# A change to a kernel

A Trainium2 kernel in raw Bass. Each change is traced through the code before it is run; then its result is given, and at the end why.

## The inputs

From the reference program:

~~~python
kernel_name = 'mk_hybrid_d1_jaxref_r4_47b1bc'
~~~

The reference program's inputs, by name, type and shape:

~~~text
L0_attn_a_x: float32 [16, 1024, 256]
L0_attn_a_Wqkv: float32 [256, 768]
L0_attn_a_Wproj: float32 [256, 256]
L0_attn_b_in_proj_w: float32 [1024, 256]
L0_attn_b_conv_w: float32 [512, 4]
L0_attn_b_conv_b: float32 [512]
L0_attn_b_x_proj_w: float32 [48, 512]
L0_attn_b_dt_proj_w: float32 [512, 16]
L0_attn_b_dt_proj_b: float32 [512]
L0_attn_b_A_log: float32 [512, 16]
L0_attn_b_D: float32 [512]
L0_attn_b_out_proj_w: float32 [256, 512]
L0_attn_b_mlp_w1: float32 [1024, 256]
L0_attn_b_mlp_w2: float32 [256, 1024]
L0_ffn_weight: float32 [256, 256]
L0_ffn_bias: float32 [256]
~~~

## The kernel

This version passes the check below. Parts that the changes do not touch are left out, as marked.

~~~python
import concourse.bass as bass
from concourse import mybir
from contextlib import ExitStack
F32 = mybir.dt.float32
BF16 = mybir.dt.bfloat16
U32 = mybir.dt.uint32
ALU = mybir.AluOpType
ACT = mybir.ActivationFunctionType
AX = mybir.AxisListType
P = 128
NB, T, C = 16, 1024, 256
NT = T // P
NC = C // P
TH = 512
NTH = T // TH
H, DH = 16, 16
HG = 4
NG = H // HG
VW = 32
PIECES = 3
RUNS = ((0, 3), (0, 2), (0, 1)), ((0, 3), (1, 3), (2, 3))
TERMS = sum(hi - lo for lo, hi in RUNS[0])
SR = DH * TERMS
DI, DS, DR, DC = 512, 16, 16, 4
ND = DI // P
# ... lines 26 to 34 left out
class Chain:
    def __init__(self, eng, sem):
        self.eng, self.sem, self.n = eng, sem, 0
    def did(self, ins):
        ins.then_inc(self.sem, 1)
        self.n += 1
        return self.n
    def wait(self, n=None):
        self.eng.wait_ge(self.sem, self.n if n is None else n)
# ... lines 44 to 65 stand in the diff
        def sb(name, shape, dt=F32):
            return ctx.enter_context(nc.sbuf_tensor(name, shape, dt))
        wqkv = sb("wqkv", [P, NC, 3 * C])
        wproj = sb("wproj", [P, NC, C])
        ipw = sb("ipw", [P, NC, 2 * DI])
        xpw = sb("xpw", [P, ND, 3 * 2 * DS + DR])
        dtw = sb("dtw", [DR, DI])
        opw = sb("opw", [P, ND, C])
        w1 = sb("w1", [P, NC, FF])
        w2 = sb("w2", [P, NF, C])
        wd = sb("wd", [P, NC, C])
        sel = sb("sel", [3 * 2 * DS, 2 * DS, P], BF16)
        identf = sb("identf", [P, P])
        identb = sb("identb", [P, P], BF16)
        mask1 = sb("mask1", [P, P], BF16)
        cosT = sb("cosT", [P, NT, DH])
        sinT = sb("sinT", [P, NT, DH])
        bias = sb("bias", [P, C])
        convw = sb("convw", [P, ND, DC])
        convb = sb("convb", [P, ND])
        dtb = sb("dtb", [P, ND])
        Aneg = sb("Aneg", [P, ND, DS])
        Dcol = sb("Dcol", [P, ND])
        mhalf = sb("mhalf", [P, NT])
        st6 = sb("st6", [P, NT, 6])
        mv = sb("mv", [P, NT, 2])
        ve = sb("ve", [P, NT])
# ... lines 93 to 100 stand in the diff
        sc = sb("sc", [P, NT // 2, 2 * NQB])
        rs = sb("rs", [P, NT // 2, 2 * NQB])
        X = sb("X", [P, NT, C])
        U = sb("U", [P, NT, C])
        XNT = sb("XNT", [P, NC, T])
        AW = 32784
        arena = sb("arena", [P, AW])
# ... lines 108 to 114 stand in the diff
        PT = [view(at, 2048).rearrange("p (s t) -> p s t", s=HG) for at in (20480, 22528, 29696)]
        OS = view(24576, 1024).rearrange("p (s t) -> p s t", s=2)
        T1 = view(26624, 1024).rearrange("p (s t) -> p s t", s=2)
        T2 = view(27648, 1024).rearrange("p (s t) -> p s t", s=2)
        QR = view(28672, 1024).rearrange("p (s t) -> p s t", s=2)
        R1 = view(29696, 1024).rearrange("p (s t) -> p s t", s=2)
        mp = view(28672, 2 * PIECES * P // 2, BF16)[0:HG * NT].rearrange("p (g n t) -> p g n t", g=2, n=PIECES)
        mr = view(29056, P)[0:HG * NT]
        Y = view(26624, 2048).rearrange("p (i c) -> p i c", i=NT)
# ... lines 124 to 132 left out
        XPW = DC - 1 + T
        XP = view(0, ND * XPW).rearrange("p (j t) -> p j t", j=ND)
        DTU = view(0, ND * T).rearrange("p (j t) -> p j t", j=ND)
        XC = view(4112, ND * T).rearrange("p (j t) -> p j t", j=ND)
        Z = view(8208, ND * T).rearrange("p (j t) -> p j t", j=ND)
        DT = view(12304, ND * T).rearrange("p (j t) -> p j t", j=ND)
        BB = view(16400, DS * TH).rearrange("p (s t) -> p s t", s=DS)
        CB = view(24592, 2 * SP2 * TH).rearrange("p (g s t) -> p g s t", g=2, s=SP2)
        DB = view(26640, 2 * SP2 * TH).rearrange("p (n s t) -> p n s t", n=2, s=SP2)
        two = [t.rearrange("p (n s t) -> p n s t", n=2, s=SP2)
               for t in (view(28688, 2 * SP2 * TH), XNT[:, :, :].rearrange("p c t -> p (c t)"))]
        HS = [two[0][:, 0], two[0][:, 1], two[1][:, 0], two[1][:, 1]]
        RM = [[view(at + C * i, C) for i in range(NT)] for at in (24592, 8192)]
        RM[1][0:NT // NTH] = [view(31248 + C * i, C) for i in range(NT // NTH)]
        SQ = [view(at, 2048).rearrange("p (i c) -> p i c", i=NT) for at in (26640, 14336)]
        TZ, TM = (view(at, 1024).rearrange("p (n t) -> p n t", n=2) for at in (28688, 13312))
        TC = view(24592, 4096).rearrange("p (j t) -> p j t", j=ND)
        DTR = view(16400, T)
        BR = view(17936, T)
        BCP = view(30736, T // 2, BF16)[0:3 * 2 * DS]
        DIAG = view(32272, ND * P).rearrange("p (j m) -> p j m", j=ND)
        HM = view(0, NF * T).rearrange("p (f t) -> p f t", f=NF)
        assert 30736 + 2048 <= AW
        PS = ctx.enter_context(nc.psum_tensor("PS", [P, 8, TH], F32))
        def bank(n):
            return PS[:, n, :]
        pcd = nc.dram_tensor("pieces_scratch", [2, H, PIECES, DH, T], BF16, kind="Internal").ap()
# ... lines 160 to 165 left out
        loads = [(wqkv[:, :, :], wqkv_in.rearrange("(c p) n -> p c n", p=P)),
# ... lines 167 to 178 left out
                 (identf[:, :], ident_in),
# ... lines 180 to 182 left out
        def quantize(own, rows, lanes):
            nb = rows // QB
            at = [own.n] * len(lanes)
            def blocks(t):
                return t.rearrange("p (n q) -> p n q", q=QB)
            def step(op):
                for n, lane in enumerate(lanes):
                    if at[n]:
                        own.wait(at[n])
                    at[n] = own.did(op(*lane))
# ... lines 193 to 210 left out
            for n, (scl, rcp, amx, v, h, a, src) in enumerate(lanes):
                own.wait(at[n])
                yield TT(v, a, src, ALU.min)
        with nc.Block() as block:
            @block.sync
            def _(sp):
                for dst, src in loads:
                    sp.dma_start(dst, src).then_inc(pre["load"], 16)
                sp.wait_ge(pre["load"], 16 * len(loads))
            @block.scalar
            def _(act):
# ... lines 222 to 224 left out
                nc.scalar.activation(wd[:, :, :], PS[:, 0, :].rearrange("p (c n) -> p c n", c=NC), ACT.Copy)
            @block.vector
            def _(dve):
                ch = Chain(dve, pre["dve"])
                dve.wait_ge(pre["load"], 16 * len(loads))
                nc.vector.tensor_copy(identb[:, :], identf[:, :])
                nc.vector.tensor_copy(mask1[:, :], mst[:, 0, :])
                nc.vector.tensor_copy(sel[:, :, :], stage[0:3 * 2 * DS])
                nc.vector.tensor_scalar(ipw[:, :, DI:], ipw[:, :, DI:], 0.5, None, ALU.mult)
                nc.vector.tensor_scalar(w1[:, :, :], w1[:, :, :], 0.5, None, ALU.mult)
# ... lines 235 to 240 stand in the diff
                    ch.link(ins)
                ch.did(nc.vector.tensor_tensor(wq.rearrange("p (n q) -> p n q", q=QB),
                                               pq[0].rearrange("p (n q) -> p n q", q=QB),
                                               wsc.unsqueeze(2).to_broadcast([P, 16, QB]), ALU.mult))
                dve.wait_ge(pre["act"], 1)
                nc.vector.tensor_scalar(Aneg[:, :, :], Aneg[:, :, :], -1.0, None, ALU.mult).then_inc(pre["pool"], 1)
            @block.tensor
            def _(pe):
                pe.wait_ge(pre["pool"], 1)
                for i in range(2):
                    for c in range(NC):
                        last = nc.tensor.transpose(PS[:, 0, c * C + i * P:c * C + (i + 1) * P],
                                                   wq[:, i * C + c * P:i * C + (c + 1) * P], identf[:, :])
                last.then_inc(pre["pe"], 1)
# ... lines 255 to 261 stand in the diff
        sem = {n: ctx.enter_context(nc.semaphore(n)) for n in names}
        nums = sorted(s.num for s in sem.values())
        assert nums == list(range(nums[0], nums[0] + len(nums)))
        def S(n):
# ... lines 266 to 290 stand in the diff
        NM = NJT * NSG
        def m_unit(n):
            jt, sg = divmod(n, NSG)
            th, j = divmod(jt, ND)
            return jt, th, j, sg
# ... lines 296 to 313 left out
        def before(which, n):
            return sum(which(k) for k in range(n))
# ... lines 316 to 330 left out
        def half(th):
            return slice(th * TH, (th + 1) * TH)
        def tiles(th):
            return slice(th * NT // NTH, (th + 1) * NT // NTH)
        def tile(i):
            return slice(i * P, (i + 1) * P)
# ... lines 337 to 340 left out
        def store_pieces(sp, tc):
            cols = slice(tc * 2 * P, (tc + 1) * 2 * P)
            sp.wait_ge(S("p3"), 2 * (tc + 1))
            for c in range(NC):
                heads = slice(c * H // NC, (c + 1) * H // NC)
                for n in range(PIECES):
                    sp.dma_start(pcd[0, heads, n, :, cols], PC[:, c, n, cols]).then_inc(S("pcd"), 16)
                    sp.dma_start(pcd[1, heads, PIECES - 1 - n, :, cols],
                                 PC[:, NC + c, n, cols]).then_inc(S("pcd"), 16)
        N_PCD = 16 * NC * 2 * PIECES
        def stack(sp, qk, heads, cols):
# ... lines 352 to 358 stand in the diff
        def ones_rows(sp, heads):
# ... lines 360 to 366 stand in the diff
            store_pieces(sp, 1)
            sp.wait_ge(S("pcd"), N_PCD * 2)
            if in_loop:
                sp.wait_ge(S("hm"), NF * NTH)
            ones_rows(sp, ALL)
            stack(sp, 1, ALL, half(0))
            store_pieces(sp, 2)
            store_pieces(sp, 3)
            sp.wait_ge(S("pcd"), N_PCD * NT // 2)
# ... lines 376 to 394 stand in the diff
            load_x(sp, next_b)
            front_transfers(sp, True)
            for p in range(NT // 2):
                sp.wait_ge(S("x1"), 3 * NT + 2 * (p + 1))
                sp.dma_start(ov[bass.ds(b, 1)].squeeze(0)[:, 2 * p:2 * p + 2, :], X[:, 2 * p:2 * p + 2, :])\
# ... lines 400 to 406 stand in the diff
        def front_power(pool):
            pool.wait_ge(S("fvar"), 1)
            nc.gpsimd.tensor_tensor(rstd[:, :], ve[:, :], mhalf[:, :], ALU.pow).then_inc(S("frstd"), 1)
        def front_pieces(pool, own, which):
            for i in which:
                pool.wait_ge(S("r1"), i + 1)
                r = R1[:, i % 2, :].rearrange("p (g t) -> p g t", g=2 * NC)
                own.link(nc.gpsimd.tensor_scalar(PC[:, :, 1, tile(i)], r, 1.0, 0.0, ALU.mult, ALU.add))
                nc.gpsimd.tensor_tensor(PC[:, :, 2, tile(i)], r, PC[:, :, 1, tile(i)], ALU.subtract)\
                  .then_inc(S("p3"), 1)
        def pool_program(pool):
# ... lines 418 to 422 left out
            def rms_power(k, th):
                r = rms[:, tiles(th)]
                pool.wait_ge(S("ms"), NT * k + NT // NTH * (th + 1))
                own.link(nc.gpsimd.tensor_scalar(r, ms[:, tiles(th)], 1.0 / C, RMS_EPS, ALU.mult, ALU.add))
                nc.gpsimd.tensor_tensor(r, r, mhalf[:, tiles(th)], ALU.pow).then_inc(S("rm"), 1)
            def quantized(f, k, th):
                pool.wait_ge(S("xn"), NT * k + NT // NTH * (th + 1))
                nc.gpsimd.tensor_tensor(X[:, tiles(th), :], X[:, tiles(th), :],
                                        bias[:, :].unsqueeze(1).to_broadcast([P, NT // NTH, C]), ALU.add)\
                  .then_inc(S("xb"), 1)
                for p in range(th * NT // 4, (th + 1) * NT // 4):
                    pool.wait_ge(S("q"), NT // 2 * f + p + 1)
                    nc.gpsimd.tensor_tensor(
                        quant_place(f, p, 0).rearrange("p (n q) -> p n q", q=QB),
# ... lines 437 to 443 stand in the diff
                    nc.gpsimd.affine_select(out=corner, in_=corner, pattern=[[0, HG], [1, P]],
                                            compare_op=ALU.is_ge, fill=0.0, base=0, channel_multiplier=-1)\
                      .then_inc(S("cut"), 1)
            layer_power(0, 0)
            layer_power(0, 1)
# ... lines 449 to 454 left out
            def times_kept_c(k):
                _, kth, _, ksg = m_unit(k)
# ... lines 457 to 462 left out
            for n in range(NM):
# ... lines 464 to 468 left out
                if sg == 2 and jt + 1 < NJT:
                    nth, nj = divmod(jt + 1, ND)
                    pool.wait_ge(S("dtl"), nth + 1)
                    pool.wait_ge(S("drl"), jt + 2)
                    nc.gpsimd.tensor_tensor(DT[:, nj, half(nth)], DT[:, nj, half(nth)], DTU[:, nj, half(nth)],
# ... lines 474 to 476 left out
                nc.gpsimd.tensor_tensor(DB[:, n % 2], DTU[:, j, half(th)].unsqueeze(1).to_broadcast([P, SP2, TH]),
# ... lines 478 to 487 left out
            pool.wait_ge(S("R"), 2 * NT)
# ... lines 489 to 496 left out
        def scalar_front(act, k):
# ... lines 498 to 503 left out
            if i < NT:
                act.wait_ge(S("v_mm"), i + 1)
                A(V[:, i, :, 0:DH], bank(4)[:, 0:C].rearrange("p (h d) -> p h d", h=H), ACT.Copy)\
# ... lines 507 to 511 left out
        def scalar_program(act):
# ... lines 513 to 517 left out
                    A(XNT[:, :, 2 * P * p:2 * P * (p + 1)], bank(6 + n % 2).rearrange("p (c t) -> p c t", c=NC),
                      ACT.Copy).then_inc(S("te_done"), 1)
            def squares(k, after, count, which=range(NT)):
                for i in which:
                    act.wait_ge(S(after), count + i + 1)
                    A(SQ[k][:, i, :], U[:, i, :], ACT.Square, accum_out=ms[:, i:i + 1]).then_inc(S("ms"), 1)
# ... lines 524 to 532 stand in the diff
                    A(PT[s % len(PT)][:, hh, 0:w], bank(t_bank(n))[:, 0:w], ACT.Exp, scale=DH ** -0.5)\
                        .then_inc(S("expd"), 1)
                if u in evac_at:
                    oc = evac_at[u]
                    act.wait_ge(S("PV"), last_of[oc] + 1)
                    if oc >= 2:
                        act.wait_ge(S("oT"), oc - 1)
                    A(OS[:, oc % 2, :], bank(6), ACT.Copy).then_inc(S("oe"), 1)
# ... lines 541 to 544 left out
            def tanh_z(k):
                act.wait_ge(S("ip"), ND * NTH + k + 1)
                if k >= 2:
                    act.wait_ge(S("z"), k - 1)
                A(TZ[:, k % 2, :], bank(z_bank(k)), ACT.Tanh).then_inc(S("tz"), 1)
            def tanh_c(m):
                act.wait_ge(S("convd"), m + 1)
                A(TC[:, m, :], XC[:, m, :], ACT.Tanh).then_inc(S("tc"), 1)
            for m in range(ND):
                for th in range(NTH):
                    n = NTH * m + th
                    act.wait_ge(S("ip"), n + 1)
                    A(XP[:, m, DC - 1 + th * TH:DC - 1 + (th + 1) * TH], bank(n % 4), ACT.Copy)\
                        .then_inc(S("xp"), 1)
                act.wait_ge(S("xp"), NTH * (m + 1))
                A(XC[:, m, :], XP[:, m, DC - 1:DC - 1 + T], ACT.Identity, scale=convw[:, m, DC - 1:DC],
                  bias=convb[:, m:m + 1]).then_inc(S("conv0"), 1)
# ... lines 562 to 568 left out
            for th in range(NTH):
                act.wait_ge(S("xpr"), th + 1)
                A(DTR[0:DR, half(th)], bank(4 + th)[SR:SR + DR, :], ACT.Copy)
                A(BCP[:, half(th)], bank(4 + th)[0:SR, :], ACT.Copy).then_inc(S("bca"), 1)
            for n in range(ND * NTH):
                th, j = divmod(n, ND)
                act.wait_ge(S("dtp"), n + 1)
                A(DT[:, j, half(th)], bank(DT_BANK[n]), ACT.Abs, bias=dtb[:, j:j + 1]).then_inc(S("dab"), 1)
                if j == ND - 1:
                    act.wait_ge(S("dab"), ND * (th + 1))
                    own.did(A(DT[:, :, half(th)], DT[:, :, half(th)], ACT.Exp, scale=-1.0))
            def spread_b(k):
                th, sg = divmod(k, NSG)
# ... lines 582 to 584 left out
                A(BB[:, SP2 * sg:SP2 * (sg + 1), :], PS[:, 6:8, :], ACT.Copy).then_inc(S("Be"), 1)
            spread_b(0)
            for th in range(NTH):
                own.wait(own.n - NTH + 1 + th)
                A(DT[:, :, half(th)], DT[:, :, half(th)], ACT.Ln, bias=1.0).then_inc(S("dtl"), 1)
            for k in range(4, ND * NTH):
                tanh_z(k)
            for n in range(NM):
# ... lines 593 to 595 left out
                for ss in range(SP2):
# ... lines 597 to 601 left out
                    A(bank(da_bank(m)), DT[:, j, half(th)], ACT.Exp,
                      scale=Aneg[:, j, SP2 * sg + ss:SP2 * sg + ss + 1]).then_inc(S("dA"), 1)
                if n >= 1:
                    _, kth, kj, ksg = m_unit(n - 1)
                    if kth < NTH - 1:
                        A(hlast[:, kj, SP2 * ksg:SP2 * (ksg + 1)], HS[(n - 1) % len(HS)][:, :, TH - 1], ACT.Copy)\
# ... lines 608 to 610 left out
                if n >= 1 and kept_c(n - 1):
                    _, _, _, ksg = m_unit(n - 1)
# ... lines 613 to 615 left out
                    A(CB[:, POOL_SG.index(ksg)], PS[:, c_bank(0):c_bank(0) + SP2, :], ACT.Copy).then_inc(S("Ce"), 1)
# ... lines 617 to 631 left out
        V_ = nc.vector
        def stats(own, i, src):
            own.did(V_.bn_stats(st6[:, i, :], src[:, i, :]))
        def variance(own, which, ready):
            own.wait()
            for i in range(NT)[which]:
                own.did(V_.bn_aggr(mv[:, i, :], st6[:, i, :]))
            own.wait()
            V_.tensor_scalar(ve[:, which], mv[:, which, 1], LN_EPS, None, ALU.add).then_inc(S(ready), 1)
        def normalize(src, dst, which, done):
            for i in range(NT)[which]:
                V_.tensor_scalar(dst(i), src[:, i, :], mv[:, i, 0:1], rstd[:, i:i + 1],
                                 ALU.subtract, ALU.mult).then_inc(S(done), 1)
# ... lines 645 to 648 left out
        def front_norm(dve):
            dve.wait_ge(S("frstd"), 1)
            normalize(XB, lambda i: XF[:, i, :], slice(0, NT), "fxn")
        def vector_front(dve, k):
# ... lines 653 to 655 left out
            if i < NT:
                dve.wait_ge(S("qk"), i + 1)
# ... lines 658 to 662 left out
                V_.tensor_tensor(t1, src, cosT[:, i, :].unsqueeze(1).to_broadcast([P, 2 * H, DH]), ALU.mult)
                for e in range(2):
                    ins = V_.tensor_tensor(t2[:, :, e::2], src[:, :, 1 - e::2],
                                           sinT[:, i, e::2].unsqueeze(1).to_broadcast([P, 2 * H, DH // 2]),
# ... lines 667 to 671 left out
                V_.tensor_tensor(QR[:, i % 2, :], T1[:, i % 2, :], T2[:, i % 2, :], ALU.add)\
                    .then_inc(S("qr"), 1)
            if i >= 1:
# ... lines 675 to 678 left out
                V_.tensor_tensor(R1[:, t % 2, :].rearrange("p (g t) -> p g t", g=2 * NC),
                                 bank(5).rearrange("p (g t) -> p g t", g=2 * NC),
                                 PC[:, :, 0, tile(t)], ALU.subtract).then_inc(S("r1"), 1)
        def vector_program(dve):
            own = Chain(dve, S("dve_own"))
            def layer_norm(k, th, dst):
                dve.wait_ge(S("rstd"), NTH * k + th + 1)
                normalize(X, dst, tiles(th), "xn")
            def add_tile(stage, base, i):
                dve.wait_ge(S("pj"), NT * stage + i + 1)
                V_.tensor_tensor(X[:, i, :], base[:, i, :], bank(row_bank(stage, i))[:, 0:C], ALU.add)\
                    .then_inc(S("x1"), 1)
            def tile_stats(stage, i):
                dve.wait_ge(S("x1"), NT * stage + i + 1)
# ... lines 693 to 707 left out
                layer_norm(k, th, lambda i: quant_rows(f, i // 2)[:, i % 2, :])
                dve.wait_ge(S("xn"), NT * k + NT // NTH * (th + 1))
                grid(f, range(th * NT // 4, (th + 1) * NT // 4))
            def rms_rows(k, th):
                dve.wait_ge(S("rm"), NTH * k + th + 1)
                for i in range(NT)[tiles(th)]:
# ... lines 714 to 746 stand in the diff
                    own.link(V_.reciprocal(r4, o4[:, :, :, DH]))
                    V_.tensor_tensor(Y[:, 4 * qc:4 * qc + 4, g * HG * DH:(g + 1) * HG * DH]
                                     .rearrange("p t (h d) -> p t h d", h=HG), o4[:, :, :, 0:DH],
                                     r4.unsqueeze(3).to_broadcast([P, 4, HG, DH]), ALU.mult).then_inc(S("y"), 1)
            dve.wait_ge(S("x_free"), 1)
# ... lines 752 to 754 left out
            dve.wait_ge(S("xb"), NTH)
# ... lines 756 to 760 left out
            own.did(V_.memset(XP[:, :, 0:DC - 1], 0.0))
            def silu_c(m):
                dve.wait_ge(S("tc"), m + 1)
                V_.scalar_tensor_tensor(out=XC[:, m, :], in0=TC[:, m, :], scalar=1.0, in1=XC[:, m, :],
                                        op0=ALU.add, op1=ALU.mult).then_inc(S("xc"), 1)
            def silu_z(k):
                m, th = divmod(k, NTH)
                dve.wait_ge(S("tz"), k + 1)
                V_.scalar_tensor_tensor(out=Z[:, m, half(th)], in0=TZ[:, k % 2, :], scalar=1.0, in1=bank(z_bank(k)),
                                        op0=ALU.add, op1=ALU.mult).then_inc(S("z"), 1)
            for m in range(ND):
                dve.wait_ge(S("conv0"), m + 1)
                own.wait()
                for k in range(DC - 2, -1, -1):
                    ins = V_.scalar_tensor_tensor(out=XC[:, m, :], in0=XP[:, m, k:k + T], scalar=convw[:, m, k:k + 1],
                                                  in1=XC[:, m, :], op0=ALU.mult, op1=ALU.add)
                    if k:
                        own.link(ins)
                    else:
                        ins.then_inc(S("convd"), 1)
# ... lines 781 to 787 left out
            for th in range(NTH):
                dve.wait_ge(S("bca"), th + 1)
                own.link(V_.tensor_tensor(BR[0:SR, half(th)], bank(4 + th)[0:SR, :], BCP[:, half(th)], ALU.subtract))
                V_.tensor_copy(BCP[32:64, half(th)], BR[32:64, half(th)])
                own.link(V_.tensor_copy(BCP[64:96, half(th)], BR[64:96, half(th)]))
                V_.tensor_tensor(BCP[64:96, half(th)], BR[64:96, half(th)], BCP[64:96, half(th)], ALU.subtract)\
                    .then_inc(S("bc"), 1)
            for n in range(ND * NTH):
                th, j = divmod(n, ND)
                dve.wait_ge(S("dtp"), n + 1)
                dve.wait_ge(S("dab"), n + 1)
                V_.tensor_scalar(DTU[:, j, half(th)], bank(DT_BANK[n]), dtb[:, j:j + 1], 0.0, ALU.add, ALU.max)\
                    .then_inc(S("drl"), 1)
            def times_u(jt):
                th, j = divmod(jt, ND)
                if jt == 0:
                    dve.wait_ge(S("dtl"), 1)
                    dve.wait_ge(S("drl"), 1)
                    own.link(V_.tensor_tensor(DT[:, j, half(th)], DT[:, j, half(th)], DTU[:, j, half(th)], ALU.add))
                else:
                    dve.wait_ge(S("dta"), jt)
                V_.tensor_tensor(DTU[:, j, half(th)], DT[:, j, half(th)], XC[:, j, half(th)], ALU.mult)\
# ... lines 810 to 814 left out
            def times_c(n):
                _, th, j, sg = m_unit(n)
# ... lines 817 to 821 left out
                V_.tensor_tensor(hs, hs, PS[:, c_bank(0):c_bank(0) + SP2, :], ALU.mult)\
                    .then_inc(S("hC"), 1)
            def gate(jt):
                th, j = divmod(jt, ND)
                dve.wait_ge(S("ys"), NSG * (jt + 1))
                V_.tensor_tensor(Z[:, j, half(th)], Z[:, j, half(th)], bank(4 + jt % 2), ALU.mult)\
                    .then_inc(S("y2"), 1)
            def add_out(i):
                dve.wait_ge(S("op"), i + 1)
                V_.tensor_tensor(U[:, i, :], U[:, i, :], bank(out_bank(i))[:, 0:C], ALU.add).then_inc(S("u1"), 1)
            for n in range(NM):
# ... lines 833 to 836 left out
                for ss in range(SP2):
# ... lines 838 to 840 left out
                    V_.tensor_tensor_scan(HS[n % len(HS)][:, ss, :], bank(da_bank(m)), DB[:, n % 2, ss, :],
# ... lines 842 to 859 left out
            variance(own, slice(0, NT), "fvar")
            for n in range(NMLP):
                if n < NF * NTH:
                    th, f = divmod(n, NF)
                    dve.wait_ge(S("th"), n + 1)
                    V_.scalar_tensor_tensor(out=HM[:, f, half(th)], in0=TM[:, n % 2, :], scalar=1.0,
# ... lines 866 to 888 left out
            dve.wait_ge(S("xb"), 2 * NTH)
            for i in range(NT):
                add_tile(3, X, i)
        MM = nc.tensor.matmul
        def tensor_front(pe, k):
            if k < NT // 2:
# ... lines 895 to 897 left out
                for tt in range(2):
                    for c in range(NC):
                        ins = nc.tensor.transpose(bank(5)[:, (2 * c + tt) * P:(2 * c + tt + 1) * P],
                                                  XF[:, 2 * k + tt, c * P:(c + 1) * P], identf[:, :])
# ... lines 902 to 904 left out
            if i < NT:
# ... lines 906 to 910 left out
                for c in range(NC):
                    ins = MM(bank(3), FNT[:, c, tile(i)], wqkv[:, c, 0:2 * C], start=c == 0, stop=c == NC - 1)
                ins.then_inc(S("qk"), 1)
                for c in range(NC):
                    ins = MM(bank(4)[:, 0:C], FNT[:, c, tile(i)], wqkv[:, c, 2 * C:3 * C],
                             start=c == 0, stop=c == NC - 1)
                ins.then_inc(S("v_mm"), 1)
            if i >= 1:
# ... lines 919 to 922 left out
                for g in range(2 * NC):
                    ins = nc.tensor.transpose(bank(5)[:, g * P:(g + 1) * P],
                                              QR[:, t % 2, g * P:(g + 1) * P], identf[:, :])
                ins.then_inc(S("qT"), 1)
        def tensor_program(pe):
            def turn(rnd, src, after, count, pairs=range(NT // 2)):
                for p in pairs:
                    n = rnd * (NT // 2) + p
                    pe.wait_ge(S(after), count(p))
                    if n >= 2:
                        pe.wait_ge(S("te_done"), n - 1)
                    for tt in range(2):
                        for c in range(NC):
                            ins = nc.tensor.transpose(bank(6 + n % 2)[:, (2 * c + tt) * P:(2 * c + tt + 1) * P],
                                                      src(p, tt)[:, c * P:(c + 1) * P], identf[:, :])
                    ins.then_inc(S("te_ready"), 1)
            def rows(stage, weights, lhs, k_tiles, rnd=None, which=range(NT)):
                for i in which:
                    if rnd is not None:
                        pe.wait_ge(S("te_done"), rnd * (NT // 2) + i // 2 + 1)
                    if i == 0 and stage:
                        pe.wait_ge(S("x1"), NT * stage)
# ... lines 945 to 947 left out
                    if i >= banks:
                        pe.wait_ge(S("x1"), NT * stage + i - banks + 1)
                    for k in range(k_tiles):
                        ins = MM(bank(row_bank(stage, i))[:, 0:C], lhs(k, i), weights[:, k, :], start=k == 0, stop=k == k_tiles - 1)
                    ins.then_inc(S("pj"), 1)
            xt = lambda k, i: XNT[:, k, tile(i)]
            def quant_products(f):
                rnd = (1, 4)[f]
                for th in range(NTH):
                    turn(rnd, lambda p, tt: quant_rows(f, p)[:, tt, :], "xd", lambda p: f * NT // 2 + p + 1,
                         range(th * NT // 4, (th + 1) * NT // 4))
                    rows((1, 3)[f], wd, xt, NC, rnd=rnd, which=range(NT)[tiles(th)])
# ... lines 960 to 1001 stand in the diff
                    if j == 0 and oc >= 1:
                        pe.wait_ge(S("oe"), oc)
                    for hh in range(HG):
                        ins = MM(PS[VW * hh:VW * (hh + 1), 6, TH - w:TH], V[:, j, g * HG + hh, :],
                                 PT[s % len(PT)][:, hh, 0:w], start=j == 0, stop=s == last_of[oc])
                    ins.then_inc(S("PV"), 1)
                if u in ot_at:
                    oc = ot_at[u]
                    pe.wait_ge(S("oe"), oc + 1)
                    if oc >= 1:
                        pe.wait_ge(S("y"), oc)
                    pe.wait_ge(S("mpiece"), maxima)
                    turned = oc + 1
# ... lines 1015 to 1021 stand in the diff
            def in_proj(n):
                m, th = divmod(n, NTH)
                pe.wait_ge(S("te_done"), 2 * (NT // 2) + (th + 1) * NT // 2 // NTH)
                for c in range(NC):
                    ins = MM(bank(n % 4 if n < ND * NTH else z_bank(n - ND * NTH)), ipw[:, c, m * P:(m + 1) * P],
                             XNT[:, c, half(th)], start=c == 0, stop=c == NC - 1)
                ins.then_inc(S("ip"), 1)
            for n in range(ND * NTH + 4):
                if n >= 4:
                    pe.wait_ge(S("xp"), n - 3)
                in_proj(n)
            for th in range(NTH):
                for j in range(ND):
                    pe.wait_ge(S("xc"), j + 1)
                    ins = MM(bank(4 + th)[0:SR + DR, :], xpw[:, j, :], XC[:, j, half(th)], start=j == 0, stop=j == ND - 1)
                ins.then_inc(S("xpr"), 1)
            for n in range(ND * NTH):
                th, j = divmod(n, ND)
# ... lines 1040 to 1045 left out
                MM(bank(DT_BANK[n]), dtw[:, tile(j)], DTR[0:DR, half(th)], start=True, stop=True)\
                    .then_inc(S("dtp"), 1)
            def spread_b(k):
                th, sg = divmod(k, NSG)
                if k >= 1:
                    pe.wait_ge(S("Be"), k)
                for ss in range(SP2):
                    ins = MM(bank(6 + ss), sel[:, SP2 * sg + ss, :], BCP[:, half(th)], start=True, stop=True)
# ... lines 1054 to 1063 left out
            def out_proj(i):
# ... lines 1065 to 1071 left out
                for k in range(ND):
                    ins = MM(bank(out_bank(i))[:, 0:C], Z[:, k, tile(i)], opw[:, k, :], start=k == 0, stop=k == ND - 1)
                ins.then_inc(S("op"), 1)
            for n in range(NM + 1):
                if n < NM:
# ... lines 1077 to 1079 left out
                    if spread_c(n):
# ... lines 1081 to 1084 left out
                        for ss in range(SP2):
                            ins = MM(bank(c_bank(ss)), sel[:, DS + SP2 * sg + ss, :], BCP[:, half(th)],
                                     start=True, stop=True)
                        ins.then_inc(S("Cg"), 1)
                if n >= 1:
# ... lines 1090 to 1097 left out
                    if sg == 0:
                        MM(bank(4 + jt % 2), DIAG[:, j, :], XC[:, j, half(th)], start=True, stop=False)
                    for ss in range(SP2):
                        ins = MM(bank(4 + jt % 2), identf[:, :], HS[k % len(HS)][:, ss, :], start=False,
# ... lines 1102 to 1106 left out
            def turn_mlp(pairs):
                turn(3, lambda p, tt: RM[1][2 * p + tt], "R", lambda p: NT + 2 * p + 2, pairs)
# ... lines 1109 to 1113 left out
            for n in range(NMLP):
                if n < NF * NTH:
                    th, f = divmod(n, NF)
# ... lines 1117 to 1121 left out
                    for c in range(NC):
                        ins = MM(bank(n % MB), w1[:, c, f * P:(f + 1) * P], XNT[:, c, half(th)],
# ... lines 1124 to 1134 left out
        with nc.Block() as block:
            @block.sync
            def _(sp):
# ... lines 1138 to 1142 left out
                sp.wait_ge(S("stack"), 16 * N_STACK)
            @block.gpsimd
            def _(pool):
# ... lines 1146 to 1150 left out
            def _(act):
# ... lines 1152 to 1154 left out
            def _(dve):
                own = Chain(dve, S("dve_own"))
                front_stats(dve, own)
                variance(own, slice(0, NT), "fvar")
# ... lines 1159 to 1162 left out
            def _(pe):
# ... lines 1164 to 1174 left out
        with nc.Block() as block:
            @block.sync
            def _(sp):
                sp.wait_ge(landed, N_OUT)
        nc.all_engine_barrier()
def shape_constants(np):
# ... lines 1181 to 1184 left out
    mask = np.stack([np.where(keep, f(0), low), np.where(keep.T, f(0), low)]).astype(f)
# ... lines 1186 to 1189 left out
    ang = np.arange(T, dtype=f)[:, None] * inv[None, :]
# ... lines 1191 to 1196 left out
def kernel(**inputs):
# ... lines 1198 to 1202 left out
    cols = lambda v: v.reshape(ND, P).T
# ... lines 1204 to 1222 left out
~~~

## The check

Each version is built for the chip and then run in the instruction-level simulator with its race detector on. The run must end, and the outputs must be finite and agree with the reference within bounds. A version can fail by a data race, a semaphore race, a deadlock, NaN or inf, wrong values, a read of memory that it has not written, or a refusal by the build. The simulator fills memory that was never written with NaN and refuses most reads of bytes that still belong to an earlier tile.

## Change 1, to the kernel above

~~~diff
--- before.py
+++ after.py
@@ -44,22 +44,30 @@
     def link(self, ins):
         self.did(ins)
         self.wait()
-S_UNITS = [(hh, i, c) for i in range(NT) for c in range(1 + (i * P) // TH) for hh in range(HG)]
-NS1 = len(S_UNITS)
+NHT = NT // NTH
+TASKS = [(g, qc) for g in range(NG) for qc in range(NTH)]
+ROUND_OF = [(k + 1) // 2 for k in range(len(TASKS))]
+NROUND = ROUND_OF[-1] + 1
+S_SEQ = [(k, hh, i, c) for k, (g, qc) in enumerate(TASKS) for i in range(qc * NHT, (qc + 1) * NHT)
+         for c in range(1 + qc) for hh in range(HG)]
+NU = len(S_SEQ)
+S_END = [sum(ROUND_OF[k] <= n for k, _, _, _ in S_SEQ) for n in range(NROUND)]
+T_STEPS = [(k, j) for k, (g, qc) in enumerate(TASKS) for j in range((qc + 1) * TH // P)]
+NST = len(T_STEPS)
+NTU = NST * HG
+LAG = 14
+T_AT = []
+for _n in range(NTU):
+    T_AT.append(max(T_AT[-1] + 1 if T_AT else 0, S_END[ROUND_OF[T_STEPS[_n // HG][0]]] + LAG))
+T_OF = {u: n for n, u in enumerate(T_AT)}
 def s_width(i, c):
     return min((i + 1) * P, (c + 1) * TH) - c * TH
 def s_share(i, c):
     return min(HG, TH // s_width(i, c))
-S_LAST = [hh % s_share(i, c) == s_share(i, c) - 1 for hh, i, c in S_UNITS]
+S_LAST = [hh % s_share(i, c) == s_share(i, c) - 1 for _, hh, i, c in S_SEQ]
 NRED = sum(S_LAST)
-T_STEPS = [(qc, j) for qc in range(NTH) for j in range((qc + 1) * TH // P)]
-NST = len(T_STEPS)
-NS2 = NST * HG
-LAG = 14
-STEP_AT = NS1 + LAG + HG - 1
-def last_step(oc):
-    g, qc = divmod(oc, NTH)
-    return NST * g + sum(1 for q, _ in T_STEPS if q <= qc) - 1
+def last_step(k):
+    return max(s for s, (m, _) in enumerate(T_STEPS) if m == k)
 def build(nc, x_in, wqkv_in, wproj_in, ipw_in, convw_in, convb_in, xpw_in, dtw_in, dtb_in, alog_in, d_in, opw_in,
           w1_in, w2_in, fw_in, fb_in, ident_in, mask_in, sel_in, cos_in, sin_in, ones_in, out):
     with ExitStack() as ctx:
@@ -93,8 +101,8 @@
         rstd = sb("rstd", [P, NT])
         ms = sb("ms", [P, NT])
         rms = sb("rms", [P, NT])
-        pm = sb("pm", [P, 2, HG, NT])
-        px = sb("px", [P, 2, HG, NT - TH // P])
+        pm = sb("pm", [P, 2, NTH, HG, NHT])
+        px = sb("px", [P, 2, HG, NHT])
         rl = sb("rl", [P, 2, 4 * HG])
         hlast = sb("hlast", [P, ND, DS])
         am = sb("am", [P, NT // 2, 2 * NQB])
@@ -108,7 +116,7 @@
         def view(at, n, dt=F32):
             a = arena[:, at:at + n]
             return a if dt is F32 else a.bitcast(dt)
-        QS = view(0, 8192, BF16).rearrange("p (h t) -> p h t", h=H)
+        QS = view(0, 8192, BF16).rearrange("p (q h t) -> p q h t", q=NTH, h=H)
         KS = view(8192, 8192, BF16).rearrange("p (h t) -> p h t", h=H)
         V = view(16384, 4096).rearrange("p (j h w) -> p j h w", j=NT, h=H)
         PC = view(20480, 6144, BF16).rearrange("p (g n t) -> p g n t", g=2 * NC, n=PIECES)
@@ -235,6 +243,7 @@
                 nc.vector.tensor_scalar(convw[:, :, :], convw[:, :, :], 0.5, None, ALU.mult)
                 nc.vector.tensor_scalar(convb[:, :], convb[:, :], 0.5, None, ALU.mult)
                 nc.vector.memset(mhalf[:, :], -0.5)
+                nc.vector.memset(pm[:, :, :, :, :], 0.0)
                 wsc, wrc, wam = (t[:, 0, 0:16] for t in (sc, rs, am))
                 fwf = fwr.rearrange("p i c -> p (i c)")
                 for ins in quantize(ch, NC * C, [(wsc, wrc, wam, *pq, fwf)]):
@@ -255,7 +264,7 @@
         nc.all_engine_barrier()
         names = ("xf_loaded x_loaded fvar frstd fxn fe_ready fe_done var rstd xn te_ready te_done "
                  "qk rope qr v_mm v_done qT p1 r1 p3 pcd stack "
-                 "S red ST expd cut PV oe oT y pmax mT mpiece mrow pj x1 q xd xb ms rm R ip xp z tz conv0 convd tc xc "
+                 "S red ST expd cut PV oe oT y pmax mT mpiece mrow0 mrow1 pj x1 q xd xb ms rm R ip xp z tz conv0 convd tc xc "
                  "xpr bca bc dtp dab drl dtl dta dtu hl diag Bg Be dA dB h hC hP Cg Ce ys y2 op u1 xu h1 th hm x_free "
                  "dve_own act_own pool_own").split()
         landed = ctx.enter_context(nc.semaphore("out_landed"))
@@ -266,25 +275,26 @@
             return sem[n]
         xv = x_in.rearrange("b (i p) c -> b p i c", p=P)
         ov = out.rearrange("b (i p) c -> b p i c", p=P)
-        last_of = [last_step(oc) for oc in range(NTH * NG)]
-        pv_at = [STEP_AT + HG * (s + 2) for s in range(NST * NG)]
-        evac_at = {pv_at[s]: oc for oc, s in enumerate(last_of)}
-        ot_at = {pv_at[s] + HG: oc for oc, s in enumerate(last_of)}
-        y_at = {pv_at[s] + HG + 2: oc for oc, s in enumerate(last_of)}
+        last_of = [last_step(k) for k in range(len(TASKS))]
+        pv_at = [T_AT[HG * s + HG - 1] + 2 * HG for s in range(NST)]
+        pv_of = {u: s for s, u in enumerate(pv_at)}
+        evac_at = {pv_at[s]: k for k, s in enumerate(last_of)}
+        ot_at = {pv_at[s] + HG: k for k, s in enumerate(last_of)}
+        y_at = {pv_at[s] + HG + 2: k for k, s in enumerate(last_of)}
         U_END = max(y_at) + 1
-        NU = NS1 * NG
-        def s_unit(n):
-            g, u = divmod(n, NS1)
-            hh, i, c = S_UNITS[u]
-            return g, hh, i, c, s_width(i, c), NRED * g + sum(S_LAST[:u]), s_share(i, c)
+        mt_at = {S_END[r] + 2: r for r in range(NROUND)}
+        pieces_at = {S_END[r] + 3: r for r in range(NROUND)}
+        def s_unit(u):
+            k, hh, i, c = S_SEQ[u]
+            return k, TASKS[k][0], hh, i, c, s_width(i, c), sum(S_LAST[:u]), s_share(i, c)
         def t_unit(n):
             s, hh = divmod(n, HG)
-            g, st = divmod(s, NST)
-            qc, j = T_STEPS[st]
+            k, j = T_STEPS[s]
+            g, qc = TASKS[k]
             q0 = max(j * P, qc * TH)
-            return s, hh, g, qc, j, q0, (qc + 1) * TH - q0
-        DIAG_STEP = [q0 == j * P for _, _, _, _, j, q0, _ in (t_unit(HG * s) for s in range(NST * NG))]
-        T6 = -(-(NU - NS1 - LAG) // 6) * 6
+            return s, hh, k, g, qc, j, q0, (qc + 1) * TH - q0
+        DIAG_STEP = [q0 == j * P for _, _, _, _, _, j, q0, _ in (t_unit(HG * s) for s in range(NST))]
+        T6 = -(-sum(u < NU for u in T_AT) // 6) * 6
         def t_bank(n):
             return 3 + n % 3 if n < T6 else n % 6
         NJT = NTH * ND
@@ -352,7 +362,7 @@
             row = 0
             for lo, hi in RUNS[qk]:
                 n = DH * (hi - lo)
-                sp.dma_start(((QS, KS)[qk])[row:row + n, heads, cols],
+                sp.dma_start(KS[row:row + n, heads, cols] if qk else QS[row:row + n, cols.start // TH, heads, :],
                              pcd[qk, heads, lo:hi, :, cols].rearrange("h n d t -> (n d) h t"))\
                   .then_inc(S("stack"), 16)
                 row += n
@@ -360,7 +370,7 @@
             at = slice(8192 + heads.start * T // 2, 8192 + heads.stop * T // 2)
             sp.dma_start(arena[SR:SR + PIECES, at], ones_in[:, 0:(heads.stop - heads.start) * T // 2])\
               .then_inc(S("stack"), 16)
-        N_STACK = 1 + 3 * len(RUNS[0])
+        N_STACK = 1 + 4 * len(RUNS[0])
         ALL = slice(0, H)
         def front_transfers(sp, in_loop):
             store_pieces(sp, 0)
@@ -376,19 +386,25 @@
             stack(sp, 1, ALL, half(1))
             if in_loop:
                 sp.wait_ge(S("pj"), NT * 3)
-            stack(sp, 0, ALL, slice(0, T))
+            for qc in range(NTH):
+                stack(sp, 0, ALL, half(qc))
         N_OUT = 16 * NT // 2
         def sync_program(sp, b, next_b):
             sp.wait_ge(landed, N_OUT)
             sp.sem_clear(landed)
             sp.sem_inc(S("x_free"), 1)
-            for g in range(NG):
-                if g:
-                    sp.wait_ge(S("mrow"), 16 * PIECES * g)
-                sp.wait_ge(S("mpiece"), g + 1)
-                for n in range(PIECES):
-                    sp.dma_start(QS[SR + n:SR + n + 1, g * HG:(g + 1) * HG, :], mp[:, g % 2, n, :])\
-                      .then_inc(S("mrow"), 16)
+            for r in range(NROUND):
+                if r:
+                    sp.wait_ge(S("mrow0"), 16 * PIECES * r)
+                if r > 1:
+                    sp.wait_ge(S("mrow1"), 16 * PIECES * (r - 1))
+                sp.wait_ge(S("mpiece"), r + 1)
+                for k, (g, qc) in enumerate(TASKS):
+                    if ROUND_OF[k] == r:
+                        part = slice((1 - qc) * HG * NHT, (2 - qc) * HG * NHT)
+                        for n in range(PIECES):
+                            sp.dma_start(QS[SR + n:SR + n + 1, qc, g * HG:(g + 1) * HG, :], mp[part, r % 2, n, :])\
+                              .then_inc(S(("mrow0", "mrow1")[qc]), 16)
             sp.wait_ge(S("dB"), NM)
             load_front(sp, next_b)
             sp.wait_ge(S("xu"), 1)
@@ -400,7 +416,8 @@
                   .then_inc(landed, 16)
             sp.wait_ge(S("x_loaded"), 16)
             sp.wait_ge(S("stack"), 16 * N_STACK)
-            sp.wait_ge(S("mrow"), 16 * PIECES * NG)
+            sp.wait_ge(S("mrow0"), 16 * PIECES * NG)
+            sp.wait_ge(S("mrow1"), 16 * PIECES * NG)
         def pad_v(own):
             nc.gpsimd.memset(V[:, :, :, DH + 1:VW], 0.0)
             own.link(nc.gpsimd.memset(V[:, :, :, DH:DH + 1], 1.0))
@@ -437,7 +454,7 @@
                         quant_place(f, p, 1).rearrange("p (n q) -> p n q", q=QB),
                         sc[:, p, :].unsqueeze(2).to_broadcast([P, 2 * NQB, QB]), ALU.mult)\
                       .then_inc(S("xd"), 1)
-            for s in range(NST * NG):
+            for s in range(NST):
                 if DIAG_STEP[s]:
                     corner = PT[s % len(PT)][:, :, 0:P]
                     pool.wait_ge(S("expd"), HG * (s + 1))
@@ -524,9 +541,9 @@
             for j in range(ND):
                 A(DIAG[:, j, :], identf[:, :], ACT.Copy, scale=Dcol[:, j:j + 1]).then_inc(S("diag"), 1)
             for u in range(U_END):
-                n = u - NS1 - LAG
-                if 0 <= n < NS2 * NG:
-                    s, hh, g, qc, j, q0, w = t_unit(n)
+                n = T_OF.get(u)
+                if n is not None:
+                    s, hh, k, g, qc, j, q0, w = t_unit(n)
                     act.wait_ge(S("ST"), n + 1)
                     if s >= len(PT):
                         act.wait_ge(S("PV"), s - len(PT) + 1)
@@ -714,33 +731,35 @@
                     V_.tensor_scalar(RM[k][i], U[:, i, :], rms[:, i:i + 1], None, ALU.mult).then_inc(S("R"), 1)
             for u in range(U_END):
                 if u < NU:
-                    g, hh, i, c, w, r, share = s_unit(u)
-                    if g >= 2 and u % NS1 == 0:
-                        dve.wait_ge(S("mT"), g - 1)
+                    k, g, hh, i, c, w, b, share = s_unit(u)
+                    r = ROUND_OF[k]
+                    if r >= 2 and u == S_END[r - 1]:
+                        dve.wait_ge(S("mT"), r - 1)
                     if hh % share == share - 1:
                         heads = slice(hh + 1 - share, hh + 1)
-                        dst = px[:, g % 2, heads, i - TH // P] if c else pm[:, g % 2, heads, i]
-                        dve.wait_ge(S("S"), r + 1)
-                        V_.tensor_reduce(out=dst, in_=bank(r % 3)[:, 0:share * w].rearrange("p (h w) -> p h w", h=share),
+                        dst = (px[:, r % 2] if c else pm[:, r % 2, 1 - TASKS[k][1]])[:, heads, i % NHT]
+                        dve.wait_ge(S("S"), b + 1)
+                        V_.tensor_reduce(out=dst, in_=bank(b % 3)[:, 0:share * w].rearrange("p (h w) -> p h w", h=share),
                                          op=ALU.max, axis=AX.X, negate=True).then_inc(S("red"), 1)
-                    if u % NS1 == NS1 - 1:
-                        dve.wait_ge(S("red"), NRED * (g + 1))
-                        V_.tensor_tensor(pm[:, g % 2, :, TH // P:], pm[:, g % 2, :, TH // P:], px[:, g % 2],
-                                         ALU.min).then_inc(S("pmax"), 1)
-                if u >= NS1 and u % NS1 == 3 and u // NS1 <= NG:
-                    g = u // NS1 - 1
+                    if r and u == S_END[r] - 1 - (r < NROUND - 1) * HG * NHT:
+                        dve.wait_ge(S("red"), sum(S_LAST[:u + 1]))
+                        V_.tensor_tensor(pm[:, r % 2, 0], pm[:, r % 2, 0], px[:, r % 2], ALU.min).then_inc(S("pmax"), 1)
+                if u in pieces_at:
+                    r = pieces_at[u]
                     mt = PS[0:HG * NT, 7, 0:P]
-                    dve.wait_ge(S("mT"), g + 1)
-                    if g >= 2:
-                        dve.wait_ge(S("mrow"), 16 * PIECES * (g - 1))
-                    own.link(V_.tensor_copy(mp[:, g % 2, 0, :], mt))
-                    own.link(V_.tensor_tensor(mr[:, :], mt, mp[:, g % 2, 0, :], ALU.subtract))
-                    own.link(V_.tensor_copy(mp[:, g % 2, 1, :], mr[:, :]))
-                    V_.tensor_tensor(mp[:, g % 2, 2, :], mr[:, :], mp[:, g % 2, 1, :], ALU.subtract)\
+                    dve.wait_ge(S("mT"), r + 1)
+                    if r >= 2:
+                        dve.wait_ge(S("mrow0"), 16 * PIECES * (r - 1))
+                    if r >= 3:
+                        dve.wait_ge(S("mrow1"), 16 * PIECES * (r - 2))
+                    own.link(V_.tensor_copy(mp[:, r % 2, 0, :], mt))
+                    own.link(V_.tensor_tensor(mr[:, :], mt, mp[:, r % 2, 0, :], ALU.subtract))
+                    own.link(V_.tensor_copy(mp[:, r % 2, 1, :], mr[:, :]))
+                    V_.tensor_tensor(mp[:, r % 2, 2, :], mr[:, :], mp[:, r % 2, 1, :], ALU.subtract)\
                         .then_inc(S("mpiece"), 1)
                 if u in y_at:
                     oc = y_at[u]
-                    g, qc = divmod(oc, NTH)
+                    g, qc = TASKS[oc]
                     o4 = bank(7).rearrange("p (t h w) -> p t h w", t=4, h=HG)
                     r4 = rl[:, oc % 2, :].rearrange("p (t h) -> p t h", t=4)
                     dve.wait_ge(S("oT"), oc + 1)
@@ -960,42 +979,43 @@
             turned = maxima = 0
             for u in range(U_END):
                 if u < NU:
-                    g, hh, i, c, w, r, share = s_unit(u)
+                    k, g, hh, i, c, w, b, share = s_unit(u)
                     h = g * HG + hh
                     at = hh % share * w
-                    if r >= 3 and not at:
-                        pe.wait_ge(S("red"), r - 2)
+                    if b >= 3 and not at:
+                        pe.wait_ge(S("red"), b - 2)
                     diag = i * P // TH == c
-                    ins = MM(bank(r % 3)[:, at:at + w], QS[0:SR, h, tile(i)], KS[0:SR, h, c * TH:c * TH + w],
+                    ins = MM(bank(b % 3)[:, at:at + w], QS[0:SR, i // NHT, h, tile(i % NHT)], KS[0:SR, h, c * TH:c * TH + w],
                              start=True, stop=not diag)
                     if diag:
-                        ins = MM(bank(r % 3)[:, at + w - P:at + w], identb[:, :], mask1[:, :], start=False, stop=True)
+                        ins = MM(bank(b % 3)[:, at + w - P:at + w], identb[:, :], mask1[:, :], start=False, stop=True)
                     if hh % share == share - 1:
                         ins.then_inc(S("S"), 1)
-                if u >= NS1 and u % NS1 == 2 and u // NS1 <= NG:
-                    g = u // NS1 - 1
-                    pe.wait_ge(S("pmax"), g + 1)
+                if u in mt_at:
+                    r = mt_at[u]
+                    pe.wait_ge(S("red"), sum(S_LAST[:S_END[r]]))
+                    if r:
+                        pe.wait_ge(S("pmax"), r)
                     if turned:
                         pe.wait_ge(S("y"), turned)
-                    maxima = g + 1
-                    nc.tensor.transpose(PS[0:HG * NT, 7, 0:P], pm[:, g % 2].rearrange("p h i -> p (h i)"), identf[:, :])\
+                    maxima = r + 1
+                    nc.tensor.transpose(PS[0:HG * NT, 7, 0:P], pm[:, r % 2].rearrange("p q h i -> p (q h i)"), identf[:, :])\
                         .then_inc(S("mT"), 1)
-                n = u - NS1 - LAG
-                if 0 <= n < NS2 * NG:
-                    s, hh, g, qc, j, q0, w = t_unit(n)
+                n = T_OF.get(u)
+                if n is not None:
+                    s, hh, k, g, qc, j, q0, w = t_unit(n)
                     h = g * HG + hh
-                    if n % NS2 == 0:
-                        pe.wait_ge(S("mrow"), 16 * PIECES * (g + 1))
+                    if hh == 0 and j == 0:
+                        pe.wait_ge(S(("mrow0", "mrow1")[qc]), 16 * PIECES * (g + 1))
                     if T6 <= n < T6 + 3:
-                        pe.wait_ge(S("red"), NRED * NG)
+                        pe.wait_ge(S("red"), NRED)
                     elif n >= 3:
                         pe.wait_ge(S("expd"), n - 2 if n < T6 else n - 5)
                     MM(bank(t_bank(n))[:, 0:w], KS[0:SR + PIECES, h, tile(j)],
-                       QS[0:SR + PIECES, h, q0:q0 + w], start=True, stop=True).then_inc(S("ST"), 1)
-                if u >= pv_at[0] and (u - pv_at[0]) % HG == 0 and (u - pv_at[0]) // HG < NST * NG:
-                    s = (u - pv_at[0]) // HG
-                    _, _, g, qc, j, q0, w = t_unit(s * HG)
-                    oc = g * NTH + qc
+                       QS[0:SR + PIECES, qc, h, TH - w:TH], start=True, stop=True).then_inc(S("ST"), 1)
+                if u in pv_of:
+                    s = pv_of[u]
+                    _, _, oc, g, qc, j, q0, w = t_unit(s * HG)
                     pe.wait_ge(S("expd"), HG * (s + 1))
                     if DIAG_STEP[s]:
                         pe.wait_ge(S("cut"), sum(DIAG_STEP[:s + 1]))
@@ -1015,7 +1035,7 @@
                     for t in range(TH // P):
                         ins = nc.tensor.transpose(bank(7)[:, tile(t)], OS[:, oc % 2, tile(t)], identf[:, :])
                     ins.then_inc(S("oT"), 1)
-            turn(0, lambda p, tt: Y[:, 2 * p + tt, :], "y", lambda p: NTH * NG)
+            turn(0, lambda p, tt: Y[:, 2 * p + tt, :], "y", lambda p: len(TASKS))
             rows(0, wproj, xt, NC, rnd=0)
             quant_products(0)
             turn(2, lambda p, tt: RM[0][2 * p + tt], "R", lambda p: 2 * p + 2)
~~~

### Trace

**Step 1. The diff, hunk by hunk.**
- Module head: `S_UNITS`, `NS1`, `STEP_AT` go. `TASKS`, `ROUND_OF`, `S_SEQ`, `S_END`, `T_STEPS`, `T_AT`, `T_OF`, `last_step(k)` come.
- `pm` is reshaped, `px` is declared with `NHT` (the same shape), and `QS` is viewed as (q h t).
- Prelude: a `memset` of `pm` on VectorE.
- Semaphores: `mrow` splits into `mrow0` and `mrow1`.
- Schedule tables: `pv_at`, `pv_of`, `mt_at`, `pieces_at`, `s_unit`, `t_unit`, `DIAG_STEP`, `T6`.
- Sync: `stack` destination, `N_STACK`, two Q stacks, a per-round mrow loop, the final waits.
- Pool, ScalarE, VectorE and TensorE loops follow the new tables (banks 0-7).

**Step 2. Tables.**
TASKS has 8 entries, (0,0),(0,1),(1,0)...(3,1). ROUND_OF = 0,1,1,2,2,3,3,4, so NROUND = 5. A qc=0 task has 16 S units and a qc=1 task 32, so NU = 192 and S_END = 16, 64, 112, 160, 192.
Reduced groups are 1+2+4+4 = 11 for qc=0 and 16+11 = 27 for qc=1, so NRED = 152. NST = 48 and NTU = 192.
T_AT runs are: task 0 at 30-45, task 1 at 78-109, task 2 at 110-125, task 3 at 126-157, task 4 at 158-173, task 5 at 174-205, task 6 at 206-221, task 7 at 222-253. They strictly increase, so `T_OF` and `pv_of` lose no key. The last PV is at 261, its turn at 265, y at 267, and U_END = 268.

**Step 3. Unpacking and layout.**
`t_unit` returns 8 values; `DIAG_STEP`, ScalarE, TensorE and PV all unpack 8. `s_unit` also returns 8, and both users unpack 8.
QS holds 2·16·512 = 16384 bf16, which is 8192 words, as before. The S read `QS[0:SR, i // NHT, h, tile(i % NHT)]` is the same token as the old `tile(i)`. In `QS[..., qc, h, TH - w:TH]`, TH−w = q0−qc·TH, which is the right column.

**Step 4. Does the stack still fill QS and get counted?**
`stack(sp, 0, ALL, half(qc))` writes `[n, 16, 512]` from a `(n d) h t` source with 512 columns, so shapes agree. Counts: 1 for ones, 6 for K, 6 for Q make 13 = `1 + 4 * len(RUNS[0])`. Both Q stacks stand behind the `pj` wait, so HM's aliased words are protected as before.

**Step 5. pm and px contents.**
`dst` uses pm index 1−qc. Round 0 writes only `pm[:, 0, 1]`; who writes `pm[:, 0, 0]` before the transpose reads it? The new `memset(pm[:, :, :, :, :], 0.0)` does, before `nc.all_engine_barrier()`. Without it that half would still be unwritten when the transpose reads it, so this line carries weight. Its four free dims fit the four step/count pairs the Trainium skill's SBUF page gives an operand, and the region is contiguous. Round 4 leaves round 2's values in `pm[:, 0, 1]`; these are finite and never sent.
px is read only for r ≥ 1, after all its 16 entries are written: for r=1 the min is at u = 63−16 = 47, task 1's last unit; for r=2 at 95; for r=4 at 191. Each waits `red` up to that unit, so the same-engine read-after-write is covered.

**Step 6. Overwriting pm in round r+2.**
At u = S_END[r−1], VectorE waits `mT >= r - 1`. Round 2 needs transpose 0 (mT 1), and round 4 needs transpose 2 (mT 3). Both are exact. The transpose itself waits `red` for all of its round and `pmax >= r`; pmax rises once per round from 1, so the count fits.

**Step 7. Row mapping and the mrow DMA.**
The transpose gives row q·16+h·4+i. `part` is rows 16-31 for qc=0 and 0-15 for qc=1. Sixteen rows of 128 equal the destination's 4·512 elements, in order h, i, t. No mismatch appears.

**Step 8. Could mrow waits be met by the wrong increments?**
mrow0 rises by 48 in rounds 0-3, mrow1 by 48 in rounds 1-4. Before round r, sync waits `mrow0 >= 48r` (r=4: 192, exactly the total) and for r>1 `mrow1 >= 48(r-1)`. Thus each semaphore has one round in flight, as the skill's DMA page demands of an in-flight slot. TensorE waits 48(g+1): (1,0) is round 1, mrow0 96; (1,1) is round 2, mrow1 96. Both are full totals of that round.
For mp slot reuse at round r, VectorE needs round r−2's DMAs: mrow0 48(r−1), mrow1 48(r−2) from r=3. At r=4 that is 144 and 96, which covers rounds through 2. At r=2, round 0 had no qc=1 task, so the missing mrow1 wait is right.

**Step 9. Bank 7, shared by mT and oT.**
Turns fall at u = 57, 121, 137, 169, 185, 217, 233, 265; y two later. Transposes of maxima fall at 18, 66, 114, 162, 194, pieces one later. Is there a cycle if a turn fell at S_END+1, where pieces precede y in one u? The values 17, 65, 113, 161, 193 meet none of the turns. At u=66, turned=1 and y is at 59; at 162, turned=3 and y at 139; at 194, turned=5 and y at 187. Each y precedes its pieces step in VectorE order. The reverse direction holds by `pe.wait_ge(S("mpiece"), maxima)`. A new mT cannot overwrite rows still being read: the previous pieces are linked before later reductions whose `red` it awaits.

**Step 10. Banks 0-6.**
S bank b%3 waits `red` b−2. T units with u<192 number 130, so T6 = 132; units 130 and 131 at u=192-193 still use banks 3-5. Units 132-134 take banks 0-2 after `red` 152. Unit 135 uses bank 3, last used by 129, and waits `expd` 130. Unit 138 (bank 0, previous 132) waits 133. All exact.
PV j=0 of task k waits `oe` k, so bank 6 is evacuated first; its first step has w=512, so it starts the whole bank.

**Step 11. Circular waits in the u loop.**
The exponential of step s waits PV s−3. In a run, PV s−3 is issued at T_AT[4s]−1, before that step's T. Evacuation at u=117 for task 1 needs the PV of the same u, issued after T, which ScalarE's own exponential also precedes. Task 3's T at 126 waits mrow1 96, from pieces at 115; VectorE reaches 115 needing only S units through 115 and transpose 114. Its y at 123 comes after. No cycle. For pieces 115, the mrow0 wait of 48 depends on mpiece 1, long done.

**Step 12. Remaining places.**
Pool's cuts walk 48 steps with the same `DIAG_STEP` sum as TensorE's wait. `turn(0, ...)` waits y 8, the number of tasks. One more semaphore brings the printed names to 86. Whether an omitted line still names `mrow` or `NS1` is not shown.

**Step 13. Weighing.**
No fault was found. The riskiest new access is the transpose of round 0, which reads a half of pm that no reduction has written in the first batch; `nc.vector.memset(pm[:, :, :, :, :], 0.0)` closes it. Next is mp reuse, closed by the two mrow waits. The remaining doubt is the five-dimension memset operand and omitted lines. The forecast is a pass.

Verdict before the run: it passes the check (chance of passing: 85 in 100).

### Result

The version passed the check. It also gave the right result on a Trainium2 chip.

## Why change 1 passed

A near version failed with a semaphore race:

~~~text
SemaphoreRace: PE (I-4178) waits for semaphore $141 mrow >= 96, which can be met by SP (I-599) (incremented it to 64), SP (I-600) (incremented it to 80), SP (I-601) (incremented it to 96) and also by SP (I-602) (incremented it to 112), SP (I-603) (incremented it to 128), SP (I-604) (incremented it to 144): on hardware the wait may pass after either.
~~~

From that version to this one (the hunks that bear on the fault; 3 others are left out):

~~~diff
--- before.py
+++ after.py
@@ -396,5 +396,7 @@
             for r in range(NROUND):
                 if r:
-                    sp.wait_ge(S("mrow"), 16 * PIECES * (2 * r - 1))
+                    sp.wait_ge(S("mrow0"), 16 * PIECES * r)
+                if r > 1:
+                    sp.wait_ge(S("mrow1"), 16 * PIECES * (r - 1))
                 sp.wait_ge(S("mpiece"), r + 1)
                 for k, (g, qc) in enumerate(TASKS):
@@ -403,5 +405,5 @@
                         for n in range(PIECES):
                             sp.dma_start(QS[SR + n:SR + n + 1, qc, g * HG:(g + 1) * HG, :], mp[part, r % 2, n, :])\
-                              .then_inc(S("mrow"), 16)
+                              .then_inc(S(("mrow0", "mrow1")[qc]), 16)
             sp.wait_ge(S("dB"), NM)
             load_front(sp, next_b)
@@ -1002,5 +1007,5 @@
                     h = g * HG + hh
                     if hh == 0 and j == 0:
-                        pe.wait_ge(S("mrow"), 16 * PIECES * (k + 1))
+                        pe.wait_ge(S(("mrow0", "mrow1")[qc]), 16 * PIECES * (g + 1))
                     if T6 <= n < T6 + 3:
                         pe.wait_ge(S("red"), NRED)
~~~

It could break most easily in the score-maximum copies of a round with two tasks. Round 1 issues six DMAs: three for k=1, which is (0,1), and three for k=2, which is (1,0). Nothing separates the two groups.

In the near version all six raised `mrow`. Before round 1 sync waited for 48. TensorE then waited `16 * PIECES * (k + 1)`, which is 96 for k=1. The message shows I-599 to I-601 reaching 64, 80 and 96, and I-602 to I-604 reaching 112, 128 and 144. Increments from k=2 could complete the 96 while rows of k=1 were still missing from `QS`.

Here `.then_inc(S(("mrow0", "mrow1")[qc]), 16)` sends the groups to two counters, and TensorE waits 48(g+1) on its own. Sync's `16 * PIECES * r` and `16 * PIECES * (r - 1)` allow the next three on a counter only after the earlier ones are full. No increment past an awaited count can therefore be issued before that count is full.

The rule is in the message, and the skill's DMA page agrees: DMAs in flight together on one semaphore can fill each other's count.

The trace in hindsight. The forecast was right. Step 8 decided it: it gave each counter one task in flight and checked the sync, VectorE and TensorE waits, which recount correctly. Two false details do not matter. Step 11's "needing only S units through 115 and transpose 114" is too narrow: before u=115 VectorE also passes the y step at u=59, which waits `oT` 1, and pieces 115 also wait `mrow0` 48, which the step itself names at its end. Step 12's "printed names to 86": `names` holds 85; 86 needs `landed` as well. Step 13 ranks the `pm` memset above the counters; no run without the memset is shown. The result settles the five-dimension memset and step 12's doubt about a leftover `mrow` or `NS1` in lines left out.

To carry over. When a change issues DMAs for two consumers in one round, check that a wait for the first group's count cannot be filled by increments of the second; each increment past a wait's count on that semaphore must be ordered after the wait or after the increments that the wait counted.
